# A change to a kernel

A Trainium2 kernel in raw Bass. Each change is traced through the code before it is run; then its result is given, and at the end why.

## The inputs

The reference program's inputs, by name, type and shape:

~~~text
L0_attn_query: float32 [16, 1024, 512]
L0_attn_key_param: float32 [1, 32, 512]
L0_attn_Wq: float32 [512, 512]
L0_attn_bq: float32 [512]
L0_attn_Wk: float32 [512, 512]
L0_attn_bk: float32 [512]
L0_attn_Wv: float32 [512, 512]
L0_attn_bv: float32 [512]
L0_attn_Wo: float32 [512, 512]
L0_attn_bo: float32 [512]
L0_ffn_Win: float32 [512, 64]
L0_ffn_bin_: float32 [64]
L0_ffn_W1: float32 [64, 16]
L0_ffn_b1: float32 [64, 16]
L0_ffn_W2: float32 [64, 16]
L0_ffn_b2: float32 [64]
L0_ffn_Wout: float32 [64, 512]
L0_ffn_bout: float32 [512]
~~~

## The kernel

This version passes the check below. Parts that the changes do not touch are left out, as marked.

~~~python
from contextlib import ExitStack
import concourse.bass as bass
from concourse import mybir
F32 = mybir.dt.float32
F32R = mybir.dt.float32r
BF16 = mybir.dt.bfloat16
I32 = mybir.dt.int32
ALU = mybir.AluOpType
ACT = mybir.ActivationFunctionType
AX = mybir.AxisListType
P = 128
GROUP = 4
UNROLL = 16
LOWEST = -3.0e38
EPS = 1e-5
LAG_X = 0
LAG_SCORE = 1
LAG_SIDE = 2
LAG_STEP = 3
LAG_COUNT = 4
LAG_CHECK = 8
LAG_PROB = 9
LAG_G = 22
LAG_XB = 22
LAG_WO = 23
LAG_NORM1 = 24
LAG_Y = 25
LAG_YT = 26
LAG_S = 27
LAG_HINGE = 30
LAG_SPLIT = 34
LAG_OUT = 34
LAG_NORM2 = 35
LAG_FINAL = 36
FILL = 3
def build_kernel(nc, query, key_param, Wq, bq, Wk, bk, Wv, bv, Wo, bo,
                 Win, bin_, W1, b1, W2, b2, Wout, bout, out):
    B, L, D = query.shape
    S = key_param.shape[1]
    M, INNER = W1.shape
    HD = Wq.shape[1]
    E = 32
    H = HD // E
    C = D // P
    TILES = B * L // P
    KH = M * INNER // P
    HPC = P // S
    SCALE = 1.0 / float(E) ** 0.5
    TOP = 8
    assert D == HD == H * S == 512 and E == S == 32 and M * 2 == P and TILES % UNROLL == 0
    HALF = L // H
# ... lines 52 to 55 left out
    with ExitStack() as ctx:
        def sb(name, shape, dt=F32):
            return ctx.enter_context(nc.sbuf_tensor(name, shape, dt))
        def sem(name):
            return ctx.enter_context(nc.semaphore(name))
        XR, YR, OR, UR, HR = 4, 16, 4, 8, 2
        GR, STAGES = 2, 2
        x_sb = sb("x_sb", [P, XR, D])
        xT_hi = sb("xT_hi", [P, C, P], F32R)
        xT_lo = sb("xT_lo", [P, C, P], F32R)
        top8 = sb("top8", [P, H, TOP])
        cum = sb("cum", [P, H, TOP])
        tau = sb("tau", [P, H])
        u_sb = sb("u_sb", [P, UR // GROUP, H, GROUP, S])
        u_raw = sb("u_raw", [P, 2, D])
        u_flat = u_sb[:].rearrange("p a h g s -> p (a h g s)")
        above = sb("above", [P, D])
        side = sb("side", [P, D], BF16)
# ... lines 74 to 85 left out
        ones_col = sb("ones_col", [P, 1])
        pT = sb("pT", [P, 2 * H * C * P])
        sum1 = sb("sum1", [P, 2])
        minus_mean1 = sb("minus_mean1", [P, 2])
        shift_sq1 = sb("shift_sq1", [P, 2])
        var1 = sb("var1", [P, 2])
        ve1 = sb("ve1", [P, 1])
        rstd1 = sb("rstd1", [P, 2])
        shift1 = sb("shift1", [P, 2])
        y_sb = sb("y_sb", [P, YR, D])
        yT = sb("yT", [P, C, P])
        s_sb = sb("s_sb", [P, 2, GROUP * P])
        hinge = sb("hinge", [P, HR, GROUP * P])
        acc = sb("acc", [P, GROUP * P])
        both = sb("both", [P, GROUP * P])
        split = sb("split", [P, GROUP * P], F32R)
        sum2 = sb("sum2", [P, 2])
        minus_mean2 = sb("minus_mean2", [P, 2])
        shift_sq2 = sb("shift_sq2", [P, 2])
        var2 = sb("var2", [P, 2])
        ve2 = sb("ve2", [P, 1])
        rstd2 = sb("rstd2", [P, 2])
        shift2 = sb("shift2", [P, 2])
        o_sb = sb("o_sb", [P, OR, D])
        A_hi = sb("A_hi", [P, C, D], F32R)
        A_lo = sb("A_lo", [P, C, D], F32R)
        G_sb = sb("G_sb", [P, GR, C, D])
        V_rep, VT_rep = G_sb[:, 0].rearrange("p c n -> p (c n)"), G_sb[:, 1, 0, :]
        G_dram = nc.dram_tensor("G_of_heads", [H, P, C * D], F32, kind="Internal").ap()
        bias_rows = sb("bias_rows", [P, D], F32R)
        pick_c = sb("pick_c", [P, P], F32R)
        bo_row = sb("bo_row", [1, D])
        ones_row = sb("ones_row", [1, P])[:]
        Win_sb = sb("Win_sb", [P, C, P])
        Wout_hi = sb("Wout_hi", [P, D], F32R)
        Wout_lo = sb("Wout_lo", [P, D], F32R)
        second = sb("second", [P, GROUP * P], F32R)
        bin_sb = sb("bin_sb", [P, 1])
        w1c = sb("w1c", [P, KH])
        b1c = sb("b1c", [P, KH])
        w2c = sb("w2c", [P, KH])
        b2c = sb("b2c", [P, 1])
        ident = sb("ident", [P, P])
        go_on = sb("go_on", [P, H, TOP])
        rank_inv = sb("rank_inv", [P, S])
        minus_half = sb("minus_half", [P, 1])
        eps = sb("eps", [P, 1])
        per_row = sb("per_row", [P, 1])
        per_row_sq = sb("per_row_sq", [P, 1])
        rest = cum[:].rearrange("p h k -> p (h k)").rearrange("p (a s) -> p a s", s=S)
        ranked = top8[:].rearrange("p h k -> p (h k)").rearrange("p (a s) -> p a s", s=S)
        ones_s = sb("ones_s", [P, S])
        tau_some = sb("tau_some", [P, HPC])
        last_split, last_second = A_hi[:, 0, :], A_lo[:, 0, :]
        Wk_sb, Wv_sb, Wq_sb, Wo_sb = (y_sb[:, n * C:(n + 1) * C, :] for n in range(4))
        WqT = u_flat[:, 0:C * D].rearrange("p (c n) -> p c n", c=C)
        kp_sb, c_full, bv_row = (
            hinge[0:S, 0, :], hinge[0:1, 1, :], s_sb[0:1, 1, :])
        Wout_sb = s_sb[:, 0, :]
        bout_row = o_sb[0:1, 2, :]
        rounded = split[0:1, :]
        K_blk = acc[:].rearrange("p (c n) -> p c n", c=C)
        bk_c = sb("bk_c", [P, C])
        bq_c = sb("bq_c", [P, C])
        kpT = o_sb[:, 0, 0:C * S].rearrange("p (c n) -> p c n", c=C)
        keysT4 = o_sb[:, 1, :].rearrange("p (c n) -> p c n", c=C)
        banks = [ctx.enter_context(nc.psum_tensor(f"bank{i}", [P, 512], F32)) for i in range(8)]
        xT_ps, z_ps, uT_ps, o_ps, ys_ps, f_ps = (
            banks[0], [banks[1], banks[2]], banks[3], [banks[4], banks[5]], banks[6], banks[7])
        G_ps = banks[4:8]
        s_x = [sem(f"s_x{i}") for i in range(XR)]
        s_store = [sem(f"s_store{i}") for i in range(OR)]
        s_xT, s_xhi, s_xlo = sem("s_xT"), sem("s_xhi"), sem("s_xlo")
        s_score, s_top, s_cum, s_cand, s_tau = sem("s_score"), sem("s_top"), sem("s_cum"), sem("s_cand"), sem("s_tau")
        s_u1, s_above, s_side, s_sums, s_sumc, s_twice, s_inv, s_step = (
            sem("s_u1"), sem("s_above"), sem("s_side"), sem("s_sums"), sem("s_sumc"), sem("s_twice"),
            sem("s_inv"), sem("s_step"))
        s_step2 = sem("s_step2")
        s_count2 = sem("s_count2")
        s_differs, s_opens, s_checked = (
            sem("s_differs"), sem("s_opens"), sem("s_checked"))
        s_u, s_uT, s_p, s_o = sem("s_u"), sem("s_uT"), sem("s_p"), sem("s_o")
        s_V, s_Vc = sem("s_V"), sem("s_Vc")
        s_vT, s_vTc, s_Gmm, s_Gev = sem("s_vT"), sem("s_vTc"), sem("s_Gmm"), sem("s_Gev")
        s_Gst = [sem(f"s_Gst{r}") for r in range(STAGES)]
        s_G = [sem(f"s_G{r}") for r in range(GR)]
        s_xr = [sem(f"s_xr{i}") for i in range(YR)]
        s_r1, s_mean1, s_var1, s_ve1, s_rstd1, s_shift1 = (
            sem("s_r1"), sem("s_mean1"), sem("s_var1"), sem("s_ve1"), sem("s_rstd1"), sem("s_shift1"))
        s_y, s_yT, s_yTc, s_s = sem("s_y"), sem("s_yT"), sem("s_yTc"), sem("s_s")
        s_sc = sem("s_sc")
        s_hinge, s_acc = sem("s_hinge"), sem("s_acc")
        s_high, s_ones = sem("s_high"), sem("s_ones")
        s_upper, s_both, s_hi, s_lo = sem("s_upper"), sem("s_both"), sem("s_hi"), sem("s_lo")
        s_f, s_r2, s_mean2, s_var2 = sem("s_f"), sem("s_r2"), sem("s_mean2"), sem("s_var2")
        s_foldc, s_folds = sem("s_foldc"), sem("s_folds")
        s_ve2, s_rstd2, s_shift2, s_final = sem("s_ve2"), sem("s_rstd2"), sem("s_shift2"), sem("s_final")
        s_const, s_wload, s_smm, s_sev, s_ready = (
            sem("s_const"), sem("s_wload"), sem("s_smm"), sem("s_sev"), sem("s_ready"))
        s_wkeys, s_wq = sem("s_wkeys"), sem("s_wq")
        s_zero, s_blk, s_c = sem("s_zero"), sem("s_blk"), sem("s_c")
        block = ctx.enter_context(nc.Block())
        SLOTS = TILES + FILL * UNROLL
        def slots(eng, slot):
            for turn in range(SLOTS // UNROLL):
                for j in range(UNROLL):
                    slot(turn, j)
        def in_range(turn, j, lag):
            return not isinstance(turn, int) or 0 <= turn * UNROLL + j - lag < TILES
        def pool_steps(turn, j):
            return isinstance(turn, int) and turn * UNROLL + j < LAG_WO
        def vector_finishes(turn):
            return isinstance(turn, int) and turn >= TILES // UNROLL
        LAST = TILES - GROUP
        ALONE_S = TILES - LAG_YT
        ALONE_F = TILES + UNROLL - LAG_OUT
        def s_place(i):
            return xT_ps if i >= ALONE_S else ys_ps
        def f_place(i):
            return uT_ps if i >= ALONE_F and i % 2 else f_ps
        def hinges(turn, j, half):
            n = turn * UNROLL + j - LAG_HINGE
            lead, q = n - n % GROUP, n % GROUP
            if 0 <= lead < LAST:
                return [(lead, 2 * q + half)]
            if lead == LAST and 2 * q < GROUP:
                return [(lead, 4 * q + 2 * half), (lead, 4 * q + 2 * half + 1)]
            return []
        def split_lead(turn, j):
            n = turn * UNROLL + j - LAG_SPLIT
            if n == LAST - 2:
                return LAST
            return n if 0 <= n < LAST and n % GROUP == 0 else None
        def split_of(lead):
            return (last_split, last_second) if lead == LAST else (split[:], second[:])
        def so_far(turn, j, lag):
            n = turn * UNROLL + j - lag + 1
            return min(max(n, 0), TILES) if isinstance(n, int) else n
        def pair_place(turn, i):
            return (turn + i // UNROLL) % 2 * (H * C * P)
        def turns_of(turn, j, lag, ring):
            return turn * (UNROLL // ring) + (j - lag) // ring
        def batches(turn, j, half):
            lead = j - LAG_PROB
            if lead % GROUP < 2 and in_range(turn, j, LAG_PROB):
                yield lead - lead % GROUP, 2 * (lead % GROUP) + half
        def u_of(i):
            return u_sb[:, i // GROUP % 2, :, i % GROUP, :]
        def spread(row):
            return row.unsqueeze(2).broadcast_to([P, H, S])
        def by_head(row):
            return row.rearrange("p (h s) -> p h s", h=H)
        PIECES = H * C
        FIRST_UNIT = 5
        def pieces(turn, j):
            unit = turn * UNROLL + j - FIRST_UNIT
            return range(HPC * unit, HPC * unit + HPC) if 0 <= unit < PIECES // HPC else range(0)
        def piece(k):
            return k // (HPC * C), k // HPC % C, k % HPC
        def group_of(turn, i):
            return turn * (UNROLL // GROUP) + i // GROUP
        KEY_LOADS, Q_LOADS, WLOADS = 3, 2, 18
        FILLS = 14 + S
        CONSTS = FILLS + 4
        @block.sync
        def _(sp):
# ... lines 252 to 275 left out
            for n, (dst, src) in enumerate(loads):
                if n == KEY_LOADS + Q_LOADS:
                    for i in range(XR):
                        sp.dma_start(x_sb[:, i, :], x_tiles[0, i]).then_inc(s_x[i], 16)
                s_load = s_wkeys if n < KEY_LOADS else s_wq if n < KEY_LOADS + Q_LOADS else s_wload
                sp.dma_start(dst, src, allow_slow_non_contiguous=True).then_inc(s_load, 16)
            assert len(loads) == KEY_LOADS + Q_LOADS + WLOADS
            LAG_STORE = LAG_FINAL + 2
            def slot(turn, j):
# ... lines 285 to 334 left out
        def _(pool):
            nc.gpsimd.memset(b2c[:], 0.0).then_inc(s_zero, 1)
            nc.gpsimd.memset(ident[:], 0.0).then_inc(s_const, 1)
            nc.gpsimd.memset(go_on[:], 1.0).then_inc(s_const, 1)
            nc.gpsimd.memset(ones_s[:], 1.0).then_inc(s_const, 1)
            nc.gpsimd.memset(K_blk, 0.0).then_inc(s_const, 1)
            nc.gpsimd.memset(bias_rows[:].bitcast(F32), 0.0).then_inc(s_const, 1)
# ... lines 342 to 349 left out
            for k in range(S):
                nc.gpsimd.memset(rank_inv[:, k:k + 1], 1.0 / (k + 1)).then_inc(s_const, 1)
            nc.gpsimd.memset(ones_col[:], 1.0).then_inc(s_const, 1)
            pool.wait_ge(s_const, FILLS)
# ... lines 354 to 361 left out
            pool.wait_ge(s_const, CONSTS)
            def mean(t0, par, s_rows, total, s_mean, minus_mean, shift_sq, s_shift):
                if not isinstance(t0, int) or t0 >= 3:
                    pool.wait_ge(s_shift, t0 - 2)
                pool.wait_ge(s_rows, t0)
                nc.gpsimd.tensor_tensor(shift_sq[:, par:par + 1], total[:, par:par + 1], per_row_sq[:],
                                        ALU.mult).then_inc(s_mean, 1)
                nc.gpsimd.tensor_tensor(minus_mean[:, par:par + 1], total[:, par:par + 1], per_row[:],
                                        ALU.mult).then_inc(s_mean, 1)
            def norm(t0, par, s_var, var, s_ve, ve, s_mean, minus_mean, s_rstd, rstd, s_shift, shift, s_used):
                if not isinstance(t0, int) or t0 >= 2:
                    pool.wait_ge(s_rstd, t0 - 1)
                pool.wait_ge(s_var, t0)
                nc.gpsimd.tensor_tensor(ve[:], var[:, par:par + 1], eps[:], ALU.add).then_inc(s_ve, 1)
                if not isinstance(t0, int) or t0 >= 3:
                    pool.wait_ge(s_used, t0 - 2)
                    pool.wait_ge(s_shift, t0 - 2)
                pool.wait_ge(s_ve, t0)
                nc.gpsimd.tensor_tensor(rstd[:, par:par + 1], ve[:], minus_half[:], ALU.pow).then_inc(s_rstd, 1)
                pool.wait_ge(s_mean, 2 * t0)
                pool.wait_ge(s_rstd, t0)
                nc.gpsimd.tensor_tensor(shift[:, par:par + 1], minus_mean[:, par:par + 1], rstd[:, par:par + 1],
                                        ALU.mult).then_inc(s_shift, 1)
            def fold(s_in, t1, row, s_out):
                halves = by_head(row[:]).rearrange("p h (a s) -> p h a s", a=2)
                pool.wait_ge(s_in, t1)
                nc.gpsimd.tensor_tensor(halves[:, :, 0, :], halves[:, :, 0, :], halves[:, :, 1, :],
                                        ALU.add).then_inc(s_out, 1)
            def slot(turn, j):
                base = turn * UNROLL
# ... lines 392 to 403 left out
                if lead is not None and lead != LAST:
                    pool.wait_ge(s_upper, lead // GROUP + 1)
                    nc.gpsimd.tensor_tensor(both[0:M, :], acc[0:M, :], both[0:M, :], ALU.add).then_inc(s_both, 1)
                    pool.wait_ge(s_hi, lead // GROUP + 1)
                    nc.gpsimd.tensor_tensor(split[M:P, :], both[0:M, :], split[0:M, :].bitcast(F32),
# ... lines 409 to 413 left out
                if in_range(turn, j, LAG_NORM2):
                    i = j - LAG_NORM2
                    mean(base + i + 1, i % 2, s_r2, sum2, s_mean2, minus_mean2, shift_sq2, s_shift2)
                if in_range(turn, j, LAG_STEP) and pool_steps(turn, j):
                    i = j - LAG_STEP
                    pool.wait_ge(s_step2, base + i + 1)
                    if not isinstance(base, int) or base + i >= UR:
                        pool.wait_ge(s_uT, base + (i - i % GROUP) - UR + GROUP)
                    nc.gpsimd.tensor_tensor(u_of(i), by_head(u_raw[:, i % 2, :]), spread(step[:]),
                                            ALU.add).then_inc(s_u, 1)
                if in_range(turn, j, LAG_SIDE):
                    i = j - LAG_SIDE
# ... lines 426 to 428 left out
        STEPS = ([("kpT", c) for c in range(C)] + [("keysT", c) for c in range(C)]
                 + [("WqT", c) for c in range(C)] + [("c", 0)] + [("A", c) for c in range(C)])
        def step_bank(n):
            return banks[4] if n == len(STEPS) - 1 else banks[n % 8]
        def done(name):
            return max(i for i, (n, _) in enumerate(STEPS) if n == name) + 1
        @block.tensor
        def _(pe):
            pe.wait_ge(s_wkeys, 16 * KEY_LOADS)
            pe.wait_ge(s_const, CONSTS)
            for n, (name, c) in enumerate(STEPS):
                ps = step_bank(n)
                if n >= 8:
                    pe.wait_ge(s_sev, done("c") if n == len(STEPS) - 1 else n - 7)
                here = slice(c * P, (c + 1) * P)
                if name == "kpT":
                    mm = nc.tensor.transpose(ps[:, 0:S], kp_sb[:, here], ident[0:S, 0:S])
                elif name == "keysT":
                    if c == 0:
                        pe.wait_ge(s_sev, done("kpT"))
                    for d in range(C):
                        mm = nc.tensor.matmul(ps[:, 0:S], Wk_sb[:, d, here], kpT[:, d, :],
# ... lines 451 to 456 left out
                elif name == "c":
                    pe.wait_ge(s_blk, C)
                    for k in range(C):
                        mm = nc.tensor.matmul(ps[0:1, k * P:(k + 1) * P], bq_c[:, k:k + 1], K_blk[:, k, :],
                                              start=True, stop=True)
                else:
                    if c == 0:
                        pe.wait_ge(s_sev, done("WqT"))
                    for k in range(C):
                        mm = nc.tensor.matmul(ps[:, k * P:(k + 1) * P], WqT[:, k, here], K_blk[:, k, :],
                                              start=True, stop=True)
                mm.then_inc(s_smm, 1)
            def three_pass(ps, hi, lo, w_hi, w_lo, start):
                for c in range(C):
                    nc.tensor.matmul(ps[:], hi[:, c, :], w_hi[:, c, :], start=start and c == 0, stop=False)
                    nc.tensor.matmul(ps[:], hi[:, c, :], w_lo[:, c, :], start=False, stop=False)
                    mm = nc.tensor.matmul(ps[:], lo[:, c, :], w_hi[:, c, :], start=False, stop=(c == C - 1))
                return mm
            def probabilities(turn, j, half):
                for lead, b in batches(turn, j, half):
                    base = turn * UNROLL
                    if b == 0:
                        pe.wait_ge(s_checked, group_of(turn, lead) + 1)
                    if not isinstance(turn, int) or base + lead + b >= 1:
                        pe.wait_ge(s_p, base + lead + b)
                    for a in range(HPC):
                        mm = nc.tensor.transpose(
                            uT_ps[:, a * P:(a + 1) * P],
                            u_sb[:, lead // GROUP % 2, HPC * b + a].rearrange("p g s -> p (g s)"), ident[:])
                    mm.then_inc(s_uT, 1)
            def slot(turn, j):
# ... lines 488 to 529 left out
                if in_range(turn, j, LAG_WO):
# ... lines 531 to 538 left out
                    for c in range(C):
                        mm = nc.tensor.matmul(o_ps[i % 2][:],
                                              pT[:, bass.ds(pair_place(turn, i) + (i % H * C + c) * P, P)],
                                              G_sb[:, i % GR, c, :], start=(c == 0), stop=(c == C - 1))
                    mm.then_inc(s_o, 1)
# ... lines 544 to 557 left out
                if in_range(turn, j, LAG_OUT):
# ... lines 559 to 565 left out
                    if not isinstance(turn, int) or base + i >= 1:
                        pe.wait_ge(s_r2, base + i - 1 if base + i > ALONE_F else base + i)
                    if base + i == ALONE_F + 1:
                        pe.wait_ge(s_p, TILES)
# ... lines 570 to 603 left out
        def _(act):
            for n, (name, c) in enumerate(STEPS):
                ps = step_bank(n)
                act.wait_ge(s_smm, n + 1)
                if name == "kpT":
                    nc.scalar.copy(kpT[:, c, :], ps[:, 0:S]).then_inc(s_sev, 1)
                elif name == "keysT":
                    nc.scalar.activation(keysT4[:, c, :].rearrange("p (a s) -> p a s", a=HPC),
                                         ps[:, 0:S].unsqueeze(1).broadcast_to([P, HPC, S]), ACT.Identity,
                                         bias=bk_c[:, c:c + 1]).then_inc(s_sev, 1)
                elif name == "WqT":
                    nc.scalar.copy(WqT[:, c, :], ps[:]).then_inc(s_sev, 1)
                elif name == "c":
                    nc.scalar.mul(c_full, ps[0:1, :], SCALE).then_inc(s_sev, 1)
                else:
                    nc.scalar.mul(A_hi[:, c, :], ps[:], SCALE).then_inc(s_sev, 1)
            def probabilities(turn, j, half):
                for lead, b in batches(turn, j, half):
                    base = turn * UNROLL
                    jc, h0 = (lead // GROUP) % C, HPC * b
                    act.wait_ge(s_uT, base + lead + b + 1)
                    if not isinstance(turn, int) or base + lead >= 2 * UNROLL:
                        act.wait_ge(s_o, base + (lead - lead % UNROLL) - 2 * UNROLL + h0 + HPC)
                    place = pT[:, bass.ds(pair_place(turn, lead) + h0 * C * P, HPC * C * P)]
                    nc.scalar.activation(place.rearrange("p (a c n) -> p a c n", a=HPC, c=C)[:, :, jc, :],
                                         uT_ps[:].rearrange("p (a n) -> p a n", a=HPC),
                                         ACT.Relu).then_inc(s_p, 1)
            def square(turn, j, lag, s_mean, s_before, n_before, shift_sq, s_ve, var, s_var):
                i = j - lag
                t0 = turn * UNROLL + i + 1
                act.wait_ge(s_mean, 2 * t0)
                if not isinstance(t0, int) or t0 >= 3:
                    act.wait_ge(s_ve, t0 - 2)
                if not isinstance(n_before, int) or n_before > 0:
                    act.wait_ge(s_before, n_before)
                nc.scalar.activation(unread[:], y_sb[:, i % YR, :], ACT.Square,
                                     bias=shift_sq[:, i % 2:i % 2 + 1], scale=1.0 / D ** 0.5,
                                     accum_out=var[:, i % 2:i % 2 + 1]).then_inc(s_var, 1)
            def make_hinge(turn, j, half):
                for lead, k in hinges(turn, j, half):
                    g = lead // GROUP
                    if k == 0:
                        act.wait_ge(s_sc, lead + GROUP)
                    if lead > 0 or k >= HR:
                        act.wait_ge(s_acc, g * KH + k - HR + 1)
                    nc.scalar.activation(hinge[:, k % HR, :], s_sb[:, g % 2, :], ACT.Relu,
                                         bias=b1c[:, k:k + 1], scale=w1c[:, k:k + 1]).then_inc(s_hinge, 1)
            def slot(turn, j):
                base = turn * UNROLL
                if in_range(turn, j, LAG_S):
                    i = j - LAG_S
                    par, q = (i // GROUP) % 2, i % GROUP
                    act.wait_ge(s_s, base + i + 1)
                    if not isinstance(turn, int) or base + i >= 2 * GROUP:
                        act.wait_ge(s_hinge, (group_of(turn, i) - 1) * KH)
                    s_ps = s_place(base + i)
                    nc.scalar.activation(s_sb[:, par, q * P:(q + 1) * P], s_ps[:, 0:P], ACT.Identity,
                                         bias=bin_sb[:]).then_inc(s_sc, 1)
                lead = split_lead(turn, j)
# ... lines 663 to 668 left out
                if in_range(turn, j, LAG_COUNT):
                    i = j - LAG_COUNT
                    act.wait_ge(s_u, base + i + 1)
                    if (not isinstance(turn, int) or base + i >= UR) and i % GROUP == 0:
                        act.wait_ge(s_differs, group_of(turn, i) - 1)
                    if not isinstance(turn, int) or base + i >= 1:
                        act.wait_ge(s_count2, base + i)
                    for s_var, lag in ((s_var1, LAG_NORM1), (s_var2, LAG_NORM2)):
                        squares = so_far(turn, j - 1, lag)
                        if not isinstance(turn, int) or squares > 0:
                            act.wait_ge(s_var, squares)
# ... lines 680 to 717 left out
                if in_range(turn, j, LAG_SIDE):
# ... lines 719 to 721 left out
                        act.wait_ge(s_sums, base + i)
                        act.wait_ge(s_sumc, base + i)
                    if (not isinstance(turn, int) or base + i >= UR) and i % GROUP == 0:
                        act.wait_ge(s_differs, group_of(turn, i) - 1)
                    nc.scalar.activation(side[:], u_raw[:, i % 2, :], ACT.Sign,
                                         accum_out=count1[:, i % UR:i % UR + 1]).then_inc(s_side, 1)
                    nc.scalar.activation(above[:], u_raw[:, i % 2, :], ACT.Relu).then_inc(s_above, 1)
                if in_range(turn, j, LAG_NORM1):
                    square(turn, j, LAG_NORM1, s_mean1, s_count2, so_far(turn, j, LAG_COUNT), shift_sq1, s_ve1,
                           var1, s_var1)
                make_hinge(turn, j, 0)
                if in_range(turn, j, LAG_NORM2):
                    square(turn, j, LAG_NORM2, s_mean2, s_var1, so_far(turn, j, LAG_NORM1), shift_sq2, s_ve2,
                           var2, s_var2)
                make_hinge(turn, j, 1)
                probabilities(turn, j, 1)
                if turn == 0 and j == 2:
                    act.wait_ge(s_V, 1)
                    nc.scalar.copy(V_rep.rearrange("p (h a d) -> p h a d", h=H, a=HPC),
                                   G_ps[1][:].rearrange("p (h d) -> p h d", h=H).unsqueeze(2).broadcast_to(
                                       [P, H, HPC, E])).then_inc(s_Vc, 1)
                if turn == 0 and j == 4:
                    act.wait_ge(s_vT, 2)
                    nc.scalar.copy(VT_rep, G_ps[0][:]).then_inc(s_vTc, 1)
                for k in pieces(turn, j):
                    act.wait_ge(s_Gmm, k + 1)
                    if k % HPC == 0 and k >= HPC * STAGES:
                        act.wait_ge(s_Gst[k // HPC % STAGES], 16 * HPC * (k // HPC // STAGES))
                    nc.scalar.copy(y_sb[:, k % (HPC * STAGES), :], G_ps[k % HPC][:]).then_inc(s_Gev, 1)
            slots(act, slot)
        @block.vector
        def _(dve):
            dve.wait_ge(s_const, CONSTS)
            for c in range(C):
                dve.wait_ge(s_sev, done("kpT") + c + 1)
                for a in range(HPC):
                    rows = slice(a * S, (a + 1) * S)
                    cp = nc.vector.tensor_copy(K_blk[rows, c, rows], keysT4[rows, c, 0:S])
                cp.then_inc(s_blk, 1)
            dve.wait_ge(s_sev, done("c"))
            nc.vector.tensor_copy(bias_rows[0:1, :], c_full).then_inc(s_c, 1)
            dve.wait_ge(s_c, 1)
            nc.vector.tensor_tensor(bias_rows[E:E + 1, :], c_full, bias_rows[0:1, :].bitcast(F32),
                                    ALU.subtract).then_inc(s_c, 1)
            for c in range(C):
                dve.wait_ge(s_sev, done("c") + c + 1)
                nc.vector.scalar_tensor_tensor(A_lo[:, c, :], step_bank(done("c") + c)[:], SCALE,
                                               A_hi[:, c, :].bitcast(F32), ALU.mult, ALU.subtract).then_inc(s_ready, 1)
            def sort_tile(par, q):
                with dve.Fori(0, H // HPC) as quarter:
                    scores = u_sb[:, par, bass.ds(quarter * HPC, HPC), bass.ds(q, 1), :].rearrange(
                        "p h g s -> p h (g s)")
                    nc.vector.tensor_copy(rest, scores)
                    dve.drain()
                    for r in range(0, S, TOP):
                        for a in range(HPC):
                            nc.vector.max(ranked[:, a, r:r + TOP], rest[:, a, :])
                        dve.drain()
                        for a in range(HPC if r + TOP < S else 0):
                            nc.vector.match_replace(rest[:, a, :], ranked[:, a, r:r + TOP], rest[:, a, :], LOWEST)
                        dve.drain()
                    for a in range(HPC):
                        nc.vector.tensor_tensor_scan(rest[:, a, :], ones_s[:], ranked[:, a, :], 0.0, ALU.mult,
                                                     ALU.add)
                    dve.drain()
                    nc.vector.scalar_tensor_tensor(rest, rest, -1.0, rank_inv[:].unsqueeze(1).broadcast_to(
                        [P, HPC, S]), ALU.add, ALU.mult)
                    dve.drain()
                    nc.vector.tensor_reduce(tau_some[:], rest, AX.X, ALU.max)
                    dve.drain()
                    nc.vector.scalar_tensor_tensor(scores, tau_some[:].unsqueeze(2).broadcast_to([P, HPC, S]), -1.0,
                                                   scores, ALU.mult, ALU.add)
                    dve.drain()
            def residual(t1, ps, s_prod, other, s_other, n_other, rows, total, s_mean, s_rows):
                dve.wait_ge(s_prod, t1)
                dve.wait_ge(s_other, n_other)
                if not isinstance(t1, int) or t1 >= 3:
                    dve.wait_ge(s_mean, 2 * t1 - 4)
                nc.vector.scalar_tensor_tensor(rows, ps[:], 0.0, other, ALU.add, ALU.add,
                                               accum_out=total).then_inc(s_rows, 1)
            def lower_half(row):
                return by_head(row[:])[:, :, 0:S // 2]
            def slot(turn, j):
                base = turn * UNROLL
                lead = j - LAG_CHECK
                checks = lead % GROUP == 0 and in_range(turn, j, LAG_CHECK)
                if checks:
                    g = group_of(turn, lead)
                    dve.wait_ge(s_count2, base + lead + GROUP)
                    if not isinstance(turn, int) or base + lead > 0:
                        dve.wait_ge(s_opens, g)
                    places = slice(lead % UR, lead % UR + GROUP)
                    nc.vector.tensor_tensor(differs[:], count1[:, places], count2[:, places],
                                            ALU.not_equal).then_inc(s_differs, 1)
                if in_range(turn, j, LAG_STEP):
                    t1 = base + (j - LAG_STEP) + 1
                    dve.wait_ge(s_foldc, t1)
                    nc.vector.tensor_reduce(sum_side[:], lower_half(side), AX.X, ALU.add).then_inc(s_sumc, 1)
                    dve.wait_ge(s_folds, t1)
                    nc.vector.tensor_reduce(sum_above[:], lower_half(above), AX.X, ALU.add).then_inc(s_sums, 1)
                    dve.wait_ge(s_sumc, t1)
                    nc.vector.tensor_scalar(twice[:], sum_side[:], float(S), 2.0, ALU.add, ALU.max).then_inc(s_twice, 1)
                if in_range(turn, j, LAG_NORM1):
                    i = j - LAG_NORM1
                    residual(base + i + 1, o_ps[i % 2], s_o, y_sb[:, i % YR, :], s_xr[i % YR],
                             32 * (turns_of(turn, j, LAG_NORM1, YR) + 1), y_sb[:, i % YR, :],
                             sum1[:, i % 2:i % 2 + 1], s_mean1, s_r1)
                if in_range(turn, j, LAG_STEP):
                    t1 = base + (j - LAG_STEP) + 1
                    dve.wait_ge(s_twice, t1)
                    nc.vector.reciprocal(twice_inv[:], twice[:]).then_inc(s_inv, 1)
                if split_lead(turn, j) == LAST:
                    dve.wait_ge(s_upper, TILES // GROUP)
                    nc.vector.tensor_tensor(both[0:M, :], acc[0:M, :], both[0:M, :], ALU.add).then_inc(s_both, 1)
                    dve.wait_ge(s_hi, TILES // GROUP)
                    nc.vector.tensor_tensor(last_split[M:P, :], both[0:M, :], last_split[0:M, :].bitcast(F32),
                                            ALU.subtract).then_inc(s_lo, 1)
                if in_range(turn, j, LAG_YT) and vector_finishes(turn):
                    i = j - LAG_YT
                    dve.wait_ge(s_yT, base + i + 1)
                    dve.wait_ge(s_s, base + i)
                    dve.wait_ge(s_yTc, base + i)
                    nc.vector.tensor_copy(yT[:].rearrange("p c n -> p (c n)"), ys_ps[:]).then_inc(s_yTc, 1)
                if in_range(turn, j, LAG_NORM2):
                    i = j - LAG_NORM2
                    residual(base + i + 1, f_place(base + i), s_f, y_sb[:, i % YR, :], s_yT, base + i + 1,
                             y_sb[:, i % YR, :], sum2[:, i % 2:i % 2 + 1], s_mean2, s_r2)
                if in_range(turn, j, LAG_FINAL) and vector_finishes(turn):
                    i = j - LAG_FINAL
                    dve.wait_ge(s_final, base + i)
                    dve.wait_ge(s_shift2, base + i + 1)
                    dve.wait_ge(s_store[i % OR], 32 * turns_of(turn, j, LAG_FINAL, OR))
                    nc.vector.tensor_scalar(o_sb[:, i % OR, :], y_sb[:, i % YR, :], rstd2[:, i % 2:i % 2 + 1],
                                            shift2[:, i % 2:i % 2 + 1], ALU.mult, ALU.add).then_inc(s_final, 1)
                if in_range(turn, j, LAG_Y) and vector_finishes(turn):
                    i = j - LAG_Y
                    dve.wait_ge(s_y, base + i)
                    dve.wait_ge(s_shift1, base + i + 1)
                    nc.vector.tensor_scalar(y_sb[:, i % YR, :], y_sb[:, i % YR, :], rstd1[:, i % 2:i % 2 + 1],
                                            shift1[:, i % 2:i % 2 + 1], ALU.mult, ALU.add).then_inc(s_y, 1)
                if in_range(turn, j, LAG_STEP):
                    t1 = base + (j - LAG_STEP) + 1
                    dve.wait_ge(s_sums, t1)
                    dve.wait_ge(s_inv, t1)
                    if not isinstance(t1, int) or t1 > 1:
                        dve.wait_ge(s_u, t1 - 1)
                    nc.vector.scalar_tensor_tensor(step[:], sum_above[:], -1.0, twice_inv[:], ALU.add,
                                                   ALU.mult).then_inc(s_step, 1)
                if in_range(turn, j, LAG_STEP):
                    i = j - LAG_STEP
                    dve.wait_ge(s_step, base + i + 1)
                    if pool_steps(turn, j):
                        nc.vector.tensor_scalar(step[:], step[:], -2.0, None, ALU.mult).then_inc(s_step2, 1)
                    else:
                        if not isinstance(base, int) or base + i >= UR:
                            dve.wait_ge(s_uT, base + (i - i % GROUP) - UR + GROUP)
                        nc.vector.scalar_tensor_tensor(u_of(i), spread(step[:]), -2.0, by_head(u_raw[:, i % 2, :]),
                                                       ALU.mult, ALU.add).then_inc(s_u, 1)
                if in_range(turn, j, LAG_SCORE) and not isinstance(turn, int):
                    dve.wait_ge(s_score, base + (j - LAG_SCORE) + 1)
                if in_range(turn, j, LAG_X):
                    i = j - LAG_X
                    dve.wait_ge(s_xhi, base + i + 1)
                    nc.vector.tensor_tensor(
                        xT_lo[:].rearrange("p c n -> p (c n)"), xT_ps[:],
                        xT_hi[:].bitcast(F32).rearrange("p c n -> p (c n)"), ALU.subtract
                    ).then_inc(s_xlo, 1)
                if turn == 0 and j == 1:
                    dve.wait_ge(s_wload, 16 * WLOADS)
                    dve.wait_ge(s_sev, len(STEPS))
                    nc.vector.tensor_copy(Wout_hi[:], Wout_sb).then_inc(s_ready, 1)
                    nc.vector.tensor_copy(rounded, bout_row).then_inc(s_c, 1)
                    dve.wait_ge(s_ready, C + 1)
                    nc.vector.tensor_tensor(Wout_lo[0:M, :], Wout_sb[0:M, :], Wout_hi[0:M, :].bitcast(F32),
                                            ALU.subtract).then_inc(s_ready, 1)
                    dve.wait_ge(s_c, 3)
                    nc.vector.tensor_copy(Wout_lo[M:M + 1, :], rounded.bitcast(F32)).then_inc(s_c, 1)
                    nc.vector.tensor_tensor(Wout_lo[M + E:M + E + 1, :], bout_row, rounded.bitcast(F32),
                                            ALU.subtract).then_inc(s_c, 1)
                if checks:
                    g = group_of(turn, lead)
                    dve.wait_ge(s_opens, g + 1)
                    nc.vector.tensor_reduce(open_any[:], uT_ps[0:1, 0:GROUP], AX.X, ALU.max)
                    dve.drain()
                    with dve.If(dve.value_load(open_any[:], min_val=0, max_val=P) > 0):
                        nc.vector.tensor_copy(open_tiles[:], uT_ps[0:1, 0:GROUP])
                        dve.drain()
                        with dve.Fori(0, GROUP) as q:
                            nc.vector.tensor_copy(open_now[:], open_tiles[:, bass.ds(q, 1)])
                            dve.drain()
                            with dve.If(dve.value_load(open_now[:], min_val=0, max_val=P) > 0):
                                sort_tile(lead // GROUP % 2, q)
                    dve.nop().then_inc(s_checked, 1)
                if in_range(turn, j, LAG_SCORE):
                    i = j - LAG_SCORE
                    if isinstance(turn, int):
                        dve.wait_ge(s_score, base + i + 1)
                    for h in range(H):
                        mx = nc.vector.max(top8[:, h, :], z_ps[i % 2][:, h * S:(h + 1) * S])
                    mx.then_inc(s_top, 1)
                if in_range(turn, j, LAG_SCORE):
                    i = j - LAG_SCORE
                    dve.wait_ge(s_top, base + i + 1)
                    nc.vector.tensor_tensor_scan(cum[:].rearrange("p h k -> p (h k)"),
                                                 go_on[:].rearrange("p h k -> p (h k)"),
                                                 top8[:].rearrange("p h k -> p (h k)"), 0.0,
                                                 ALU.mult, ALU.add).then_inc(s_cum, 1)
                hinge_step(turn, j, 0)
                if in_range(turn, j, LAG_SCORE):
                    i = j - LAG_SCORE
                    dve.wait_ge(s_cum, base + i + 1)
                    nc.vector.scalar_tensor_tensor(cum[:], cum[:], -1.0, rank_inv[:, 0:TOP].unsqueeze(1).broadcast_to([P, H, TOP]), ALU.add,
                                                   ALU.mult).then_inc(s_cand, 1)
                hinge_step(turn, j, 1)
                if in_range(turn, j, LAG_SCORE):
                    i = j - LAG_SCORE
                    dve.wait_ge(s_cand, base + i + 1)
                    nc.vector.tensor_reduce(tau[:], cum[:], AX.X, ALU.max).then_inc(s_tau, 1)
                    dve.wait_ge(s_tau, base + i + 1)
                    if not isinstance(base, int) or base + i >= 2:
                        dve.wait_ge(s_u, base + i - 1)
                    nc.vector.tensor_tensor(by_head(u_raw[:, i % 2, :]), by_head(z_ps[i % 2][:]),
                                            spread(tau[:]), ALU.subtract).then_inc(s_u1, 1)
            def hinge_step(turn, j, half):
                for lead, k in hinges(turn, j, half):
                    g = lead // GROUP
                    dve.wait_ge(s_hinge, g * KH + k + 1)
                    if k == 0:
                        if lead > 0:
                            dve.wait_ge(s_both, g)
                        nc.vector.tensor_scalar(acc[:], hinge[:, k % HR, :], w2c[:, k:k + 1], b2c[:],
                                                ALU.mult, ALU.add).then_inc(s_acc, 1)
                    else:
                        dve.wait_ge(s_acc, g * KH + k)
                        nc.vector.scalar_tensor_tensor(acc[:], hinge[:, k % HR, :], w2c[:, k:k + 1],
                                                       acc[:], ALU.mult, ALU.add).then_inc(s_acc, 1)
            slots(dve, slot)
_INS = ['query', 'key_param', 'Wq', 'bq', 'Wk', 'bk', 'Wv', 'bv', 'Wo', 'bo']
_FFN = ['Win', 'bin_', 'W1', 'b1', 'W2', 'b2', 'Wout', 'bout']
_NAMES = ['L0_attn_' + n for n in _INS] + ['L0_ffn_' + n for n in _FFN]
_OUTS = [((16, 1024, 512), 'float32')]
def kernel(**inputs):
    import numpy as _np
    import concourse.bacc as _bacc
    from concourse import mybir as _mybir
    from concourse.bass_utils import run_bass_kernel_spmd as _run
    nc = _bacc.Bacc("TRN2", target_bir_lowering=False, num_devices=1)
    arrays, args = {}, []
    for name in _NAMES:
        a = _np.ascontiguousarray(inputs[name])
        arrays[f"in_{name}_dram"] = a
        args.append(nc.dram_tensor(f"in_{name}_dram", a.shape, _mybir.dt.from_np(a.dtype), kind="ExternalInput").ap())
    for i, (shape, dtype) in enumerate(_OUTS):
        dt = _mybir.dt.from_np(_np.dtype(dtype))
        args.append(nc.dram_tensor(f"out_{i}_dram", shape, dt, kind="ExternalOutput").ap())
    build_kernel(nc, *args)
    r = _run(nc, [arrays], core_ids=[0])
    got = tuple(r.results[0][f"out_{i}_dram"] for i in range(len(_OUTS)))
    return got[0]
~~~

## The check

Each version is built for the chip and then run in the instruction-level simulator with its race detector on. The run must end, and the outputs must be finite and agree with the reference within bounds. A version can fail by a data race, a semaphore race, a deadlock, NaN or inf, wrong values, a read of memory that it has not written, or a refusal by the build. The simulator fills memory that was never written with NaN and refuses most reads of bytes that still belong to an earlier tile.

## Change 1, to the kernel above

~~~diff
--- before.py
+++ after.py
@@ -132,10 +132,8 @@
         eps = sb("eps", [P, 1])
         per_row = sb("per_row", [P, 1])
         per_row_sq = sb("per_row_sq", [P, 1])
-        rest = cum[:].rearrange("p h k -> p (h k)").rearrange("p (a s) -> p a s", s=S)
-        ranked = top8[:].rearrange("p h k -> p (h k)").rearrange("p (a s) -> p a s", s=S)
+        rest, ranked = u_raw[:, 1, :].rearrange("p (h s) -> p h s", h=H), sb("ranked", [P, H, S // TOP, TOP])
         ones_s = sb("ones_s", [P, S])
-        tau_some = sb("tau_some", [P, HPC])
         last_split, last_second = A_hi[:, 0, :], A_lo[:, 0, :]
         Wk_sb, Wv_sb, Wq_sb, Wo_sb = (y_sb[:, n * C:(n + 1) * C, :] for n in range(4))
         WqT = u_flat[:, 0:C * D].rearrange("p (c n) -> p c n", c=C)
@@ -768,30 +766,34 @@
                 nc.vector.scalar_tensor_tensor(A_lo[:, c, :], step_bank(done("c") + c)[:], SCALE,
                                                A_hi[:, c, :].bitcast(F32), ALU.mult, ALU.subtract).then_inc(s_ready, 1)
             def sort_tile(par, q):
-                with dve.Fori(0, H // HPC) as quarter:
-                    scores = u_sb[:, par, bass.ds(quarter * HPC, HPC), bass.ds(q, 1), :].rearrange(
-                        "p h g s -> p h (g s)")
-                    nc.vector.tensor_copy(rest, scores)
+                scores = u_sb[:, par, :, bass.ds(q, 1), :].rearrange("p h g s -> p h (g s)")
+                nc.vector.tensor_copy(rest, scores)
+                dve.drain()
+                for h in range(H):
+                    nc.vector.max(top8[:, h, :], rest[:, h, :])
+                dve.drain()
+                nc.vector.tensor_copy(ranked[:, :, 0, :], top8[:])
+                with dve.Fori(1, S // TOP) as r:
+                    for h in range(H):
+                        nc.vector.match_replace(rest[:, h, :], top8[:, h, :], rest[:, h, :], LOWEST)
                     dve.drain()
-                    for r in range(0, S, TOP):
-                        for a in range(HPC):
-                            nc.vector.max(ranked[:, a, r:r + TOP], rest[:, a, :])
-                        dve.drain()
-                        for a in range(HPC if r + TOP < S else 0):
-                            nc.vector.match_replace(rest[:, a, :], ranked[:, a, r:r + TOP], rest[:, a, :], LOWEST)
-                        dve.drain()
-                    for a in range(HPC):
-                        nc.vector.tensor_tensor_scan(rest[:, a, :], ones_s[:], ranked[:, a, :], 0.0, ALU.mult,
-                                                     ALU.add)
+                    for h in range(H):
+                        nc.vector.max(top8[:, h, :], rest[:, h, :])
                     dve.drain()
-                    nc.vector.scalar_tensor_tensor(rest, rest, -1.0, rank_inv[:].unsqueeze(1).broadcast_to(
-                        [P, HPC, S]), ALU.add, ALU.mult)
-                    dve.drain()
-                    nc.vector.tensor_reduce(tau_some[:], rest, AX.X, ALU.max)
-                    dve.drain()
-                    nc.vector.scalar_tensor_tensor(scores, tau_some[:].unsqueeze(2).broadcast_to([P, HPC, S]), -1.0,
-                                                   scores, ALU.mult, ALU.add)
-                    dve.drain()
+                    nc.vector.tensor_copy(ranked[:, :, bass.ds(r, 1), :].rearrange("p h a k -> p h (a k)"), top8[:])
+                dve.drain()
+                for h in range(H):
+                    nc.vector.tensor_tensor_scan(rest[:, h, :], ones_s[:], ranked[:, h].rearrange("p r k -> p (r k)"),
+                                                 0.0, ALU.mult, ALU.add)
+                dve.drain()
+                nc.vector.scalar_tensor_tensor(rest, rest, -1.0, rank_inv[:].unsqueeze(1).broadcast_to(
+                    [P, H, S]), ALU.add, ALU.mult)
+                dve.drain()
+                nc.vector.tensor_reduce(tau[:], rest, AX.X, ALU.max)
+                dve.drain()
+                nc.vector.scalar_tensor_tensor(scores, tau[:].unsqueeze(2).broadcast_to([P, H, S]), -1.0,
+                                               scores, ALU.mult, ALU.add)
+                dve.drain()
             def residual(t1, ps, s_prod, other, s_other, n_other, rows, total, s_mean, s_rows):
                 dve.wait_ge(s_prod, t1)
                 dve.wait_ge(s_other, n_other)
@@ -888,7 +890,6 @@
                     ).then_inc(s_xlo, 1)
                 if turn == 0 and j == 1:
                     dve.wait_ge(s_wload, 16 * WLOADS)
-                    dve.wait_ge(s_sev, len(STEPS))
                     nc.vector.tensor_copy(Wout_hi[:], Wout_sb).then_inc(s_ready, 1)
                     nc.vector.tensor_copy(rounded, bout_row).then_inc(s_c, 1)
                     dve.wait_ge(s_ready, C + 1)
~~~

### Trace

1. The diff, hunk by hunk.
 - Declarations: `rest` moves from `cum` to `u_raw[:, 1, :]` viewed as [P,16,32]. `ranked` moves from `top8` to a new [P,16,4,8] F32 tensor. `tau_some` goes.
 - `sort_tile`: the quarter loop becomes whole-row work over H = 16 heads. `Fori(1, 4)` runs the remaining rounds, and `top8` and `tau` serve as scratch.
 - Slot (turn 0, j 1): `dve.wait_ge(s_sev, len(STEPS))` is removed.

2. Shapes. H = 512/32 = 16, S = 32, TOP = 8, so `rest` holds 512 elements, one `u_raw` half. `scores` is [P,16,1,32] folded to [P,16,32]. `ranked[:, :, bass.ds(r,1), :]` folds to [P,16,8], the shape of `top8`. `ranked[:, h]` folds to [P,32]. All operands are SBUF F32 on Vector, within partition rows. The shapes agree.

3. Space. `ranked` adds 16·4·8·4 = 2048 bytes per partition.
 - Large tensors: x_sb 8192, xT pair 4096, top8/cum/tau 1088, u_sb 16384, u_raw 4096, above 2048, side 1024, pT 65536. Subtotal 102464.
 - y_sb 32768, yT 2048, s_sb and hinge 8192, acc/both/split 6144, o_sb 8192: 159808.
 - A pair 16384, G_sb 16384, bias_rows 2048, pick_c 512, bo_row 2048, ones_row 512, Win_sb 2048, Wout pair 4096, second 2048: 205888.
 - ident, go_on, rank_inv, ones_s: 1280, giving 207168.
 - The 26 printed small tensors, at 32 bytes each as an assumed padding, give 832: 208000.
 - Left-out lines 74 to 85 hold `unread`, counts, sums and `open_*`. With `unread` as F32 [P,512] they come to about 2560: 210560. Adding 2048 gives 212608, against 208 KiB = 212992, the usable size the Trainium skill's SBUF page gives approximately. It appears to fit by a few hundred bytes, subject to the hidden lines.

4. Does the removed wait order something? STEPS has 4+4+4+1+4 = 17 entries and `done("c")` is 13. The Vector preamble already executes `dve.wait_ge(s_sev, done("c") + c + 1)` for c = 3, which is 17. The semaphore only counts up, so the removed wait was already met before slot 0. `Wout_sb` is still covered by `s_wload`.

5. Order inside the new sort. Copy to `rest`, drain, sixteen `max` into `top8`, drain, copy `top8` to `ranked[...,0,:]`. In trip r = 1, `match_replace` reads `top8` and edits `rest`, with the copy only reading `top8`; a drain follows. `max` then overwrites `top8` after that drain, another drain, then the copy. Trip r = 3 fills ranks 24 to 31, and `dve.drain()` after the loop precedes the scans. Scan, scale, reduce and subtraction are each separated by a drain. All 32 ranks of all 16 heads are written before they are read. The arithmetic equals the old one.

6. Are `top8` and `tau` live at the check? They are used for tile j-1 only later in the same slot, beginning with `nc.vector.max(top8...)`. Tile j-2's uses came one slot earlier on Vector, and the `dve.drain()` after `open_any` closes them. Both are free.

7. Is `u_raw[:, 1, :]` live? Checks fall at j a multiple of 4. Take slot 8: lead 0. Tile 6 sits in half 0, and tile 7 is written into half 1 after the check. Half 1 holds tile 5, whose step is issued earlier in slot 8. ACT's reads for tile 5 are finished: Vector waited on `s_foldc` and `s_folds` at 6, and the folds follow `side` and `above`. From slot 24 on, Vector itself reads half 1 in the step, ahead of the drain.

8. In slot 8, though, `pool_steps` holds since 8 < 23. Vector only issues `step`·(-2) with `s_step2`, and Pool reads `by_head(u_raw[:, i % 2, :])` for tile 5, incrementing `s_u` to 6. What makes the sort's write wait for that read? The check waits on `s_count2` ≥ 4, covering tiles 0 to 3. Writing `step` waited on `s_u` ≥ 5, tile 4. ACT's count in slot 8 waits for `s_u` 5. The wait covering tile 5 is `dve.wait_ge(s_u, base + i - 1)` with i = 7, value 6, and it stands after the check. No printed line orders them. The PE lines behind `s_opens` are left out.

9. The same gap stands at slots 12, 16 and 20 (tiles 9, 13, 17). At slot 24 the step is on Vector, and in the last check, slot 132, tile 127's step was done in slot 130. The exposure is thus four checks, leads 0, 4, 8 and 12.

10. Those writes lie inside `dve.If(... > 0)`, twice. They execute only if a row in tiles 0 to 15 has `count1` unequal to `count2`, that is, the one step from the top-8 threshold has not settled the support. The design gives this branch as a rare fallback. The inputs are not printed. If no early tile opens, no sort write is executed and nothing collides.

11. Weighing. The removed wait was redundant, the rewritten sort is ordered by its drains, and space is tight but seems to hold. The riskiest access is the copy into `u_raw[:, 1, :]` against Pool's read in slots 8 to 20. What closes it on ordinary data is the `dve.If` on `open_any`; if an early tile does open, it is a data race. The forecast leans slightly to a pass, with a data race as the main alternative.

Verdict before the run: it passes the check (chance of passing: 56 in 100).

### Result

The version failed with a data race.

~~~text
RaceCondition: Single-core race (core 0)
WRITE(u_raw) without proper synchronization with prior op READ(u_raw) which is Pool instruction #86, but this WRITE is only synchronized with Pool instructions through #85.
Prior Instruction I-1551 :  PL TensorTensor wait:S[s_uT]>=4 out=[dt.float32@u_sb_set+32:[[4096, 128], [128, 16], [1, 32]]] in=[dt.float32@u_raw_set+512:[[1024, 128], [1, 512]], dt.float32@step_set:[[16, 128], [1, 16], [0, 32]]] op=AluOpType.add  update:S[s_u]++1
Current Instruction I-18392 : DVE TensorCopy out=[dt.float32@u_raw_set+512:[[1024, 128], [1, 512]]] in=[dt.float32@u_sb_set:R[DVE_tmp_18399][[4096, 128], [128, 16], [1, 32]]] 
~~~

## Trying a fix

Steps 8 and 9 found this. The prior read, I-1551 at offset 512 with `s_uT` at 4, is Pool's step for tile 9 in slot 12. Current I-18392 is the sort's copy into `rest`. The check must first wait for `s_u` 10, not covered by Pool #85.

~~~diff
--- before.py
+++ after.py
@@ -903,4 +903,5 @@
                     g = group_of(turn, lead)
                     dve.wait_ge(s_opens, g + 1)
+                    dve.wait_ge(s_u, so_far(turn, j, LAG_STEP))
                     nc.vector.tensor_reduce(open_any[:], uT_ps[0:1, 0:GROUP], AX.X, ALU.max)
                     dve.drain()
~~~

The wait asks for 6, 10, 14 and 18 in slots 8 to 20, which covers Pool's latest step, and is capped at 128 for the last check. No cycle appears: Pool's step needs `s_step2` from earlier in the slot and `s_uT` from groups already checked. Vector asked for the same `s_u` counts later in those slots. It adds no memory. The rest of the new sort is drained, so only a fault hidden behind this first message weighs against a pass. Chance of passing: 88 in 100.

The patched version passed the check.

The patch cures the fault: the check waits for Pool's latest step before the sort can write, and the whole rewrite stays. The run confirms this in the simulator; the patched version was not run on a chip. The wait stands outside the `dve.If`, so in slots 8, 12, 16 and 20 Vector gives up overlapping the check with Pool's step even if nothing opens. From slot 24 it waits on Vector's own increments. "No cycle appears" rested partly on left-out Pool and PE lines. No other printed place needs mending.

## Why change 1 failed

The Trainium skill's architecture page gives the rule: engines run in parallel, and unsynchronised access to the same memory is a real hazard. A wait for Pool's read must stand before the first Vector write, and the one that existed stood after the check. In the original kernel the sort's scratch lay in `cum`, `top8` and `tau_some`, which no printed line of another engine touches, so reusing that scratch needed no wait on Pool.

On a chip a late Pool read could take sort data as tile 9's scores; not run.

The trace in hindsight. Step 8 found the missing order and step 9 named slot 12 and tile 9. The error is in steps 10 and 11. Step 10 says "The design gives this branch as a rare fallback", which no printed line states. Step 11 then says "What closes it on ordinary data is the `dve.If` on `open_any`". A condition on data orders nothing: the body runs as soon as one row that the check reads as open appears. It was assumed, with the inputs unprinted, that no exposed group opens. A fault that depends only on entering a supported branch, with four groups exposed, should have outweighed that guess.

Why slot 8 was not reported is not shown; likely no tile of group 0 opened. Step 3 assumed the paddings and the sizes of the left-out tensors, so its "few hundred bytes" is only an estimate, though the build did fit. Step 4 holds: the patched version also lacks the `s_sev` wait and passed.

To carry over. When scratch is moved onto a buffer that another engine reads, find the wait, direct or through a chain of semaphores, that covers that engine's last read of the old contents, and check that it stands before the first new write. A runtime `If` around the write is not an ordering and should not lower the risk without evidence about the data.
